# A change to a kernel

A Trainium2 kernel in raw Bass. Each change is traced through the code before it is run; then its result is given, and at the end why.

## The inputs

From the reference program:

~~~python
kernel_name = 'mk_xattn_seq_d2_seqx_r8_e36e69'
~~~

The reference program's inputs, by name, type and shape:

~~~text
x: float32 [64, 128, 128]
ctx_1024: float32 [64, 77, 128]
mask_Bx1xSxS2_fk0: float32 [64, 1, 128, 77]
L0_xattn_Wq: float32 [128, 128]
L0_xattn_bq: float32 [128]
L0_xattn_Wk: float32 [128, 128]
L0_xattn_bk: float32 [128]
L0_xattn_Wv: float32 [128, 128]
L0_xattn_bv: float32 [128]
L0_xattn_Wo: float32 [128, 128]
L0_xattn_bo: float32 [128]
L0_xattn_gamma: float32 [128]
L0_xattn_beta: float32 [128]
L1_xattn_attn_norm_w: float32 [128]
L1_xattn_to_qkv_w: float32 [128, 3072]
L1_xattn_to_out_w: float32 [1024, 128]
L1_xattn_persist_mem: float32 [16, 16, 64]
L1_xattn_mem_pool_norm_w: float32 [128]
L1_xattn_to_mem_tokens_w: float32 [128, 128]
L1_xattn_ff_norm_w: float32 [128]
L1_xattn_ff_w1: float32 [128, 682]
L1_xattn_ff_b1: float32 [682]
L1_xattn_ff_w2: float32 [341, 128]
L1_xattn_ff_b2: float32 [128]
~~~

## The kernel

This version passes the check below. Parts that the changes do not touch are left out, as marked.

~~~python
from contextlib import ExitStack
from functools import partial
import numpy as np
import concourse.bass as bass
from concourse import mybir
ALU = mybir.AluOpType
ACT = mybir.ActivationFunctionType
F32 = mybir.dt.float32
BF16 = mybir.dt.bfloat16
F32R = mybir.dt.float32r
AX_X = mybir.AxisListType.X
B, S, D = 64, 128, 128
S2 = 77
H = 16
HD0 = D // H
GROUP = 4
DH = 64
INNER = H * DH
PAIRS = H // 2
SEG = 64
NSEG = S // SEG
NPM, NM = 16, 16
PRE = 1 + NPM
VROW = HD0 * GROUP + HD0
KEYS = SEG + PRE
VW = DH + 1
DFF = 341
FCH = 3
FROWS = [128, 128, DFF - 256]
LN_EPS, RMS_EPS = 1e-5, 1.1920929e-07
CLAMP = 50.0
BANK = 512
NEG = -1e30
CHUNKS = 4
QK = ("q0", "k0", "q1", "k1")
def banks(ctx, nc, psum, stage, first_bank, n_banks, tasks, same_bank=()):
    names = [t[0] for t in tasks]
    steps_on = [n > 0 and name not in same_bank for n, name in enumerate(names)]
    place = [sum(steps_on[:n + 1]) % n_banks for n in range(len(names))]
    fills = [ctx.enter_context(nc.semaphore(f"{stage}_bank{first_bank + n}_filled")) for n in range(n_banks)]
    def in_bank_of(task):
        n = names.index(task)
        users = [m for m in range(len(names)) if place[m] == place[n]]
        return users, users.index(n)
    def at(task):
        return psum[:, first_bank + place[names.index(task)], :]
    def fill(task):
        return fills[place[names.index(task)]]
    def is_filled(task, seq):
        users, position = in_bank_of(task)
        return fill(task), seq * len(users) + (position + 1)
    def is_free(task, seq):
        users, position = in_bank_of(task)
        _, read, k, per_seq = tasks[users[position - 1]]
        if position > 0:
            return read, seq * per_seq + k
        return read, 0 if first(seq) else seq * per_seq + (k - per_seq)
    return at, fill, is_filled, is_free
def steps(semaphore, *names):
    return semaphore, lambda name, seq: seq * len(names) + (names.index(name) + 1)
def wait(eng, signal_count):
    signal, count = signal_count
    if not (isinstance(count, int) and count <= 0):
        eng.wait_ge(signal, count)
def passed(eng, signal):
    eng.sem_inc(signal, 1)
def first(seq):
    return isinstance(seq, int) and seq == 0
def build(nc, seq_pack, mask_t, ctx_in, cross_pack, cols_pack, rows_pack, to_qkv_w, to_out_w, persist_mem, to_mem_tokens_w, ff_w1, ff_w2,
          c_rope, c_tables, c_select, out):
    with ExitStack() as ctx:
        def sb(name, shape, dt=F32):
            return ctx.enter_context(nc.sbuf_tensor(name, shape, dt))
        def sem(name):
            return ctx.enter_context(nc.semaphore(name))
        psum = ctx.enter_context(nc.psum_tensor("psum", [128, 8, BANK], F32))
        memv_dram = nc.dram_tensor("memv_dram", (B, INNER), F32, kind="Internal").ap()
        cross_w = sb("cross_w", [128, 5 * D + GROUP])
        wq, wk, wv, wo, ident = (cross_w[:, D * n:D * (n + 1)] for n in range(5))
# ... lines 80 to 86 left out
        BQ, BK, BV, NW, PW, FW = range(6)
# ... lines 88 to 96 left out
        shift_b = sb("shift_b", [128, S], BF16)
        seq_in = sb("seq_in", [128, S + S2 + D])
        xT, ctxT, x_sb = seq_in[:, 0:S], seq_in[:, S:S + S2], seq_in[:, S + S2:]
        maskT = sb("maskT", [S2, S])
        wT = sb("wT", [S2, S])
        xb = sb("xb", [S, D])
        q0T = sb("q0T", [D, S])
        k0T = sb("k0T", [D, S2])
        kmask = sb("kmask", [D, GROUP, S2])
        v0 = sb("v0", [S2, GROUP, GROUP * VROW])
        ones0 = sb("ones0", [S2, GROUP * VROW])
        z0 = sb("z0", [S2, H, S])
        rden0 = sb("rden0", [128, S])
        c0T = sb("c0T", [D, S])
        r0 = sb("r0", [S, D])
        t0g = sb("t0g", [S, D])
        y = sb("y", [S, D])
        ysq = sb("ysq", [S, D])
        xn = sb("xn", [S, D])
        st0 = sb("st0", [S, 16])
        bn0 = sb("bn0", [S, 6])
        y_keep = sb("y_keep", [S, D])
# ... lines 119 to 124 left out
        vall = [sb(f"vall{s}", [KEYS, H * VW]) for s in range(NSEG)]
# ... lines 126 to 136 left out
        half_gate = sb("half_gate", [128, FCH, S])
        tanh_gate = sb("tanh_gate", [128, FCH, S])
# ... lines 139 to 142 left out
        HALF = (S2 + 1) // 2
# ... lines 144 to 162 left out
        zeros_step = sem("zeros_step")
        zeros_set = sem("zeros_set")
# ... lines 165 to 170 left out
        inputs_in = sem("inputs_in")
        wT_ready = sem("wT_ready")
        xb_ready = sem("xb_ready")
        k0_ready = sem("k0_ready")
        qkv0_ready = sem("qkv0_ready")
        kmask_ready = sem("kmask_ready")
        z_ready = sem("z_ready")
        clip_ready = sem("clip_ready")
        exp0_ready = sem("exp0_ready")
        c0T_ready = sem("c0T_ready")
        var0_ready, rstd0_ready = sem("var0_ready"), sem("rstd0_ready")
        ms0_ready, rms0_ready = sem("ms0_ready"), sem("rms0_ready")
        ms1_ready, rms1_ready = sem("ms1_ready"), sem("rms1_ready")
        centred_ready = sem("centred_ready")
        r_ready = sem("r_ready")
        xn_ready = sem("xn_ready")
        cross_step = sem("cross_step")
        ykeep_ready = sem("ykeep_ready")
        xnT_lo_ready = sem("xnT_lo_ready")
# ... lines 190 to 208 left out
        x1b_ready = sem("x1b_ready")
        gate_ready = sem("gate_ready")
        sT_ready = sem("sT_ready")
        tanh_step = sem("tanh_step")
        silu_ready = sem("silu_ready")
        out_ready = sem("out_ready")
        out_stored = sem("out_stored")
        cross_at, cross_fill, cross_filled, cross_free = banks(ctx, nc, psum, "cross", 0, 2, [
            ("qkv", qkv0_ready, 1, 1), *[(f"score{t}", z_ready, t + 1, 4) for t in range(4)],
            ("pv", c0T_ready, 1, 1), ("wo", r_ready, 1, 1)])
        self_at, self_fill, self_filled, self_free = banks(ctx, nc, psum, "self", 2, 4, [
            ("xnT", xnT_lo_ready, 1, 1), ("q0", rope_ready, 1, 4), ("k0", rope_ready, 2, 4), ("v0", v_ready, 1, 2),
            ("q1", rope_ready, 3, 4), ("k1", rope_ready, 4, 4),
            *[(f"{name}T", q_ready if name[0] == "q" else k_ready, int(name[1]) + 1, 2) for name in QK],
            ("v1", v_ready, 2, 2),
            *[(f"max{t}", max_ready, t + 1, 4) for t in range(4)],
            *[(f"score{t}", probs_ready, t + 1, 4) for t in range(4)],
            *[(f"pv{t}", o_ready, t + 1, 4) for t in range(4)]])
        ff_at, ff_fill, ff_filled, ff_free = banks(ctx, nc, psum, "ff", 6, 2, [
# ... lines 228 to 230 left out
        cross_steps = steps(cross_step, "rden0", "bn", "mean", "y")
# ... lines 232 to 240 left out
        CROSS_WEIGHTS_IN, WEIGHTS_IN = 16 * len(cross_loads), 16 * len(weight_loads)
        chunk = [slice(HALF * k // CHUNKS, HALF * (k + 1) // CHUNKS) for k in range(CHUNKS)]
        def columns(name):
            lo = INNER * (name[0] == "k") + BANK * int(name[1])
            return slice(lo, lo + BANK)
        block = ctx.enter_context(nc.Block())
        def pipeline(eng, body, rest_of_setup=lambda: None):
            body(0, None, None)
            rest_of_setup()
            body(1, 0, None)
            body(2, 1, 0)
            with eng.Fori(1, B - 2) as i:
                body(i + 2, i + 1, i)
            body(None, B - 1, B - 2)
            body(None, None, B - 1)
        @block.sync
        def _(sp):
            for dst, src in cross_loads:
                sp.dma_start(dst, src).then_inc(cross_w_in, 16)
            def rest_of_setup():
                sp.dma_start(wqkv[:], to_qkv_w).then_inc(wqkv_in, 16)
                for k, tokens in enumerate(chunk):
                    for half in range(2):
                        n = min(tokens.stop, S2 - HALF * half) - tokens.start
                        lo = HALF * half + tokens.start
                        sp.dma_start(ctx_all[B * half:B * (half + 1), tokens.start:tokens.start + n, :],
                                     ctx_in[:, lo:lo + n, :]).then_inc(ctx_all_in[k], 16)
                for dst, src in weight_loads:
                    sp.dma_start(dst, src).then_inc(w_in, 16)
                sp.wait_ge(zeros_set, 3)
                for s in range(NSEG):
                    sp.dma_start(vall[s][SEG + 1:KEYS, 0:H * VW].rearrange("n (h w) -> n h w", h=H)[:, :, 0:DH],
                                 persist_mem.rearrange("h n d -> n h d")).then_inc(pm_v_in, 16)
            def store(f):
                sp.wait_ge(out_ready, f + 1)
                passed(sp, sp_passed)
                sp.dma_start(out[bass.ds(f, 1), :, :].rearrange("b s d -> (b s) d"), out_sb[:]).then_inc(out_stored, 16)
            def body(c, a, f):
                if c is not None:
                    if not first(c):
                        wait(sp, cross_filled("qkv", c - 1))
                        passed(sp, sp_passed)
                    wait(sp, (xb_ready, c))
                    passed(sp, sp_passed)
                    wait(sp, (wT_ready, c))
                    passed(sp, sp_passed)
                    sp.dma_start(seq_in[:], seq_pack[bass.ds(c, 1), :, :].rearrange("b p n -> (b p) n")).then_inc(inputs_in, 16)
                    sp.dma_start(maskT[:], mask_t[bass.ds(c, 1), :, :].rearrange("b k s -> (b k) s")).then_inc(inputs_in, 16)
                if a is not None:
                    if first(a):
                        sp.wait_ge(setup_act, 4)
                        sp.dma_start(memv_dram, memv[:]).then_inc(memv_stored, 16)
                        sp.wait_ge(memv_stored, 16)
                    else:
                        wait(sp, self_filled("pv3", a - 1))
                        passed(sp, sp_passed)
                    for s in range(NSEG):
                        sp.dma_start(vall[s][SEG:SEG + 1, 0:H * VW].rearrange("n (h w) -> n h w", h=H)[:, :, 0:DH],
                                     memv_dram[bass.ds(a, 1), :].rearrange("b (h d) -> b h d", h=H)).then_inc(memv_in, 16)
                if f is not None and not first(f):
                    store(f - 1)
            pipeline(sp, body, rest_of_setup)
            store(B - 1)
            sp.wait_ge(out_stored, 16 * B)
        @block.gpsimd
        def _(pool):
            nc.gpsimd.memset(nhalf[:], -0.5).then_inc(nhalf_set, 1)
            for t in (v0, ones0, *vall, half_gate, tanh_gate):
                nc.gpsimd.memset(t[:], 0.0).then_inc(zeros_step, 1)
            pool.wait_ge(zeros_step, 6)
            nc.gpsimd.memset(ones0[:].rearrange("k (r w) -> k r w", r=GROUP)[:, :, 0:HD0], 1.0).then_inc(zeros_set, 1)
            for s in range(NSEG):
                nc.gpsimd.memset(vall[s][:, 0:H * VW].rearrange("n (h w) -> n h w", h=H)[:, :, DH:VW], 1.0).then_inc(zeros_step, 1)
            pool.wait_ge(zeros_step, 8)
            for s in range(NSEG):
                mem_col = vall[s][SEG:SEG + 1, 0:H * VW].rearrange("n (h w) -> n h w", h=H)[:, :, DH:VW]
                nc.gpsimd.memset(mem_col, float(NM)).then_inc(zeros_set, 1)
            pool.wait_ge(setup_dve, 1)
            def body(c, a, f):
                def rotated(name):
                    pool.wait_ge(rope_ready, a * 4 + (QK.index(name) + 1))
                    sl = columns(name)
                    nc.gpsimd.tensor_tensor(ra[:, sl], ra[:, sl], rb[:, sl], ALU.add).then_inc(rot_ready, 1)
                def clamped(t):
                    lim = CLAMP * float(HD0) ** 0.5
                    zt = z0[:, 4 * t:4 * t + 4, :]
                    pool.wait_ge(z_ready, c * 4 + (t + 1))
                    passed(pool, pool_passed)
                    nc.gpsimd.tensor_scalar(zt, zt, lim, -lim, ALU.min, ALU.max).then_inc(clip_ready, 1)
                if c is not None:
                    pool.wait_ge(k0_ready, c + 1)
                    nc.gpsimd.tensor_tensor(kmask[:], headmask.unsqueeze(2).broadcast_to([D, GROUP, S2]),
                                            k0T[:].unsqueeze(1).broadcast_to([D, GROUP, S2]), ALU.mult).then_inc(kmask_ready, 1)
                if f is not None:
                    pool.wait_ge(ms1_ready, f + 1)
                    nc.gpsimd.tensor_tensor(st1[:, 2:3], st1[:, 0:1], nhalf[:], ALU.pow).then_inc(rms1_ready, 1)
                if a is not None:
                    if first(a):
                        pool.wait_ge(setup_dve, 4)
                        nc.gpsimd.tensor_tensor(pool_st[:, 1:2], pool_st[:, 0:1], nhalf[0:B, :], ALU.pow).then_inc(setup_pool, 1)
                    rotated("q0")
                    rotated("k0")
                if c is not None:
                    clamped(0)
                    clamped(1)
                if a is not None:
                    rotated("q1")
                    rotated("k1")
                if c is not None:
                    clamped(2)
                    clamped(3)
                if a is not None:
                    if first(a):
                        pool.wait_ge(setup_act, 3)
                    else:
                        wait(pool, self_filled("score3", a - 1))
                    mk = memk[:, bass.ds(a, 1), :].rearrange("p b c -> p c b").unsqueeze(2).broadcast_to([128, PAIRS, NSEG, 1])
                    nc.gpsimd.tensor_copy(kall[:, :, :, SEG:SEG + 1], mk).then_inc(memk_ready, 1)
                if f is not None:
                    pool.wait_ge(gate_ready, f + 1)
                    wait(pool, (sT_ready, f))
                    nc.gpsimd.tensor_tensor(ug[:], tanh_gate[:], half_gate[:], ALU.mult).then_inc(tanh_step, 1)
                    pool.wait_ge(tanh_step, f + 1)
                    nc.gpsimd.tensor_tensor(ug[:], ug[:], half_gate[:], ALU.add).then_inc(silu_ready, 1)
                if c is not None:
                    pool.wait_ge(inputs_in, c * 32 + 32)
                    wait(pool, (xn_ready, c))
                    nc.gpsimd.tensor_tensor(xb[:], x_sb[:], bo_rep[:], ALU.add).then_inc(xb_ready, 1)
                    if first(c):
                        pool.wait_ge(wqkv_hi_ready, 1)
                        nc.gpsimd.tensor_tensor(wqkv_lo[:], wqkv[:], wqkv_hi[:].bitcast(F32), ALU.subtract).then_inc(wqkv_lo_ready, 1)
                if a is not None:
                    pool.wait_ge(xn_ready, a + 1)
                    wait(pool, (x1_ready, a))
                    passed(pool, pool_passed)
                    nc.gpsimd.tensor_scalar(y_keep[:], y[:], 1.0, 0.0, ALU.mult, ALU.add).then_inc(ykeep_ready, 1)
                if f is not None:
                    pool.wait_ge(x1_ready, f + 1)
                    wait(pool, (out_ready, f))
                    nc.gpsimd.tensor_tensor(x1b[:], x1[:], b2_rep[:], ALU.add).then_inc(x1b_ready, 1)
                if c is not None:
                    pool.wait_ge(var0_ready, c + 1)
                    nc.gpsimd.tensor_tensor(st0[:, 3:4], st0[:, 2:3], nhalf[:], ALU.pow).then_inc(rstd0_ready, 1)
                    pool.wait_ge(ms0_ready, c + 1)
                    nc.gpsimd.tensor_tensor(st0[:, 6:7], st0[:, 4:5], nhalf[:], ALU.pow).then_inc(rms0_ready, 1)
            pipeline(pool, body)
        @block.scalar
        def _(act):
            copy = lambda out, in_, **k: nc.scalar.activation(out, in_, ACT.Copy, **k)
            bank = lambda n: psum[:, n, :]
            act.wait_ge(nhalf_set, 1)
            nc.scalar.activation(table_in[:], nhalf[0:1, :], ACT.Exp)
            act.wait_ge(cross_w_in, CROSS_WEIGHTS_IN)
            act.wait_ge(setup_dve, 1)
            act.wait_ge(zeros_set, 3)
            def rest_of_setup():
                act.wait_ge(w_in, WEIGHTS_IN)
                for n in range(FCH):
                    nc.scalar.mul(half_bg[0:FROWS[n], n:n + 1], ff_bias[0:FROWS[n], 1, n:n + 1], 0.5)
            def memory_tokens():
                act.wait_ge(setup_pe, 3)
                copy(pool_nT[:], bank(6)[:, 0:B], scale=cols[:, PW:PW + 1]).then_inc(setup_act, 1)
                act.wait_ge(setup_pe, 4)
                copy(memT[:], bank(7)[:, 0:B]).then_inc(setup_act, 1)
                act.wait_ge(setup_pe, 5)
                copy(memk[:].rearrange("p b c -> p c b"), bank(6).rearrange("p (c b) -> p c b", c=PAIRS))
                copy(memv[:, 0:BANK], bank(7)[0:B, :], scale=float(NM)).then_inc(setup_act, 1)
                act.wait_ge(setup_pe, 6)
                copy(memv[:, BANK:2 * BANK], bank(6)[0:B, :], scale=float(NM))
                pk = bank(7)[:, 0:PAIRS * NPM].rearrange("p (c n) -> p c n", c=PAIRS)
                for s in range(NSEG):
                    last = copy(kall[:, :, s, SEG + 1:KEYS], pk)
                last.then_inc(setup_act, 1)
            def body(c, a, f):
                def values(t):
                    wait(act, self_filled(f"v{t}", a))
                    for s in range(NSEG):
                        dst = vall[s][0:SEG, VW * 8 * t:VW * 8 * (t + 1)].rearrange("n (h w) -> n h w", h=8)[:, :, 0:DH]
                        last = copy(dst, self_at(f"v{t}")[SEG * s:SEG * (s + 1), :].rearrange("n (h d) -> n h d", h=8))
                    last.then_inc(v_ready, 1)
                def turned(t):
                    wait(act, self_filled(f"q{t}T", a))
                    copy(qT[:, 4 * t:4 * t + 4, :].rearrange("p c i -> p (c i)"), self_at(f"q{t}T")).then_inc(q_ready, 1)
                def heads(t):
                    wait(act, ff_filled(f"oT{t}", f))
                    copy(oT[:, 4 * t:4 * t + 4, :].rearrange("p c s -> p (c s)"), ff_at(f"oT{t}")).then_inc(oT_ready, 1)
                def exp_cross(t):
                    act.wait_ge(clip_ready, c * 4 + (t + 1))
                    zt = z0[:, 4 * t:4 * t + 4, :]
                    nc.scalar.activation(zt, zt, ACT.Exp, scale=float(HD0) ** -0.5).then_inc(exp0_ready, 1)
                if a is not None:
                    wait(act, self_filled("xnT", a))
                    copy(xnT_hi[:], self_at("xnT")[:, 0:S], scale=cols[:, NW:NW + 1]).then_inc(xnT_hi_ready, 1)
                if f is not None:
                    heads(0)
                    heads(1)
                if c is not None:
                    wait(act, cross_filled("qkv", c))
                    p = cross_at("qkv")
                    wait(act, (kmask_ready, c))
                    nc.scalar.activation(k0T[:], p[:, S:S + S2], ACT.Identity, bias=cols[:, BK:BK + 1]).then_inc(k0_ready, 1)
                    nc.scalar.activation(q0T[:], p[:, 0:S], ACT.Identity, bias=cols[:, BQ:BQ + 1])
                    copy(v0[:].rearrange("k g (r w) -> k g r w", r=GROUP)[:, :, :, 0:HD0],
                         p[0:S2, 256:384].rearrange("k (g r d) -> k g r d", g=GROUP, r=GROUP)).then_inc(qkv0_ready, 1)
                if f is not None:
                    wait(act, ff_filled("hnT", f))
                    copy(hnT[:], ff_at("hnT")[:, 0:S], scale=cols[:, FW:FW + 1]).then_inc(hnT_ready, 1)
                if c is not None:
                    act.wait_ge(inputs_in, c * 32 + 32)
                    wait(act, (z_ready, c * 4))
                    copy(wT[:], maskT[:], scale=0.5, bias=0.5).then_inc(wT_ready, 1)
                if c is not None and first(c):
                    act.wait_ge(wqkv_in, 16)
                    copy(wqkv_hi[:], wqkv[:]).then_inc(wqkv_hi_ready, 1)
                if a is not None:
                    if first(a):
                        memory_tokens()
                    values(0)
                if f is not None:
                    wait(act, ff_filled("gate", f))
                    for n in range(FCH):
                        m = FROWS[n]
                        for dst, function in ((tanh_gate, ACT.Tanh), (half_gate, ACT.Identity)):
                            last = nc.scalar.activation(dst[0:m, n, :], ff_at("gate")[0:m, S * n:S * (n + 1)], function,
                                                        scale=0.5, bias=half_bg[0:m, n:n + 1])
                    last.then_inc(gate_ready, 1)
                if a is not None:
                    turned(0)
                if c is not None:
                    exp_cross(0)
                    for t in range(1, 4):
                        exp_cross(t)
                if a is not None:
                    turned(1)
                    values(1)
                    act.wait_ge(shift_filled, a + 1)
                    copy(shift_b[0:2 * H, :], shift_at[0:2 * H, :]).then_inc(shift_ready, 1)
                    for t in range(4):
                        wait(act, self_filled(f"score{t}", a))
                        nc.scalar.activation(probs[:, 4 * t:4 * t + 4, :].rearrange("k n i -> k (n i)"),
                                             self_at(f"score{t}")[0:KEYS, :], ACT.Exp, scale=float(DH) ** -0.5).then_inc(probs_ready, 1)
            pipeline(act, body, rest_of_setup)
        @block.vector
        def _(dve):
            V = nc.vector
            def then(ins, steps_of, name, seq):
                semaphore, done = steps_of
                ins.then_inc(semaphore, 1)
                wait(dve, (semaphore, done(name, seq)))
            dve.wait_ge(cross_w_in, CROSS_WEIGHTS_IN)
            dve.wait_ge(setup_pe, 1)
            V.tensor_tensor(bo_rep[:], psum[:, 2, 256:256 + D], bo_rep[:], ALU.add).then_inc(setup_dve, 1)
            dve.wait_ge(zeros_set, 3)
            V.memset(ctx_all[B:2 * B, S2 - HALF:HALF, :], 0.0).then_inc(ctx_sums_step, 1)
            dve.wait_ge(ctx_sums_step, 1)
            def sum_tokens(k):
                dve.wait_ge(ctx_all_in[k], 32)
                V.reduce_sum(ctx_sums[:, k, :], ctx_all[:, chunk[k], :].rearrange("p s d -> p d s"), AX_X).then_inc(ctx_sums_step, 1)
            sum_tokens(0)
            sum_tokens(1)
            def rest_of_setup():
                sum_tokens(3)
                dve.wait_ge(ctx_sums_step, CHUNKS + 1)
                V.reduce_sum(ctx_sums[:, CHUNKS, :], ctx_sums[:, 0:CHUNKS, :].rearrange("p s d -> p d s"), AX_X).then_inc(setup_dve, 1)
                dve.wait_ge(w_in, WEIGHTS_IN)
            def context_means():
                dve.wait_ge(setup_pe, 2)
                V.tensor_scalar(pool_n[:, 0, :], psum[0:B, 7, 0:D], 1.0 / S2, None, ALU.mult).then_inc(setup_dve, 1)
                dve.wait_ge(setup_dve, 3)
                V.tensor_tensor_reduce(out=pool_n[:, 1, :], in0=pool_n[:, 0, :], in1=pool_n[:, 0, :], scale=1.0 / D, scalar=RMS_EPS,
                                       op0=ALU.mult, op1=ALU.add, accum_out=pool_st[:, 0:1]).then_inc(setup_dve, 1)
            def normalised_means():
                dve.wait_ge(setup_pool, 1)
                V.tensor_scalar(pool_n[:, 2, :], pool_n[:, 0, :], pool_st[:, 1:2], None, ALU.mult).then_inc(setup_dve, 1)
            def cast_tables():
                V.tensor_copy(ident_b[:], ident[:])
                V.tensor_copy(causal_b[:], stage2[:, 0:SEG])
                V.tensor_copy(shift_b[:], stage2[:, 2 * SEG:2 * SEG + S])
                V.tensor_copy(select_b[:].rearrange("p n k -> p (n k)"), stage[:]).then_inc(consts_cast, 1)
            def body(c, a, f):
                def rotary(name):
                    wait(dve, self_filled(name, a))
                    sl = columns(name)
                    p = self_at(name).rearrange("n (h d) -> n h d", h=8)
                    V.tensor_tensor(ra[:, sl].rearrange("n (h d) -> n h d", h=8), p,
                                    rope[:, 0, :].unsqueeze(1).broadcast_to([S, 8, DH]), ALU.mult)
                    p = self_at(name).rearrange("n (h e t) -> n h e t", h=8, t=2)[:, :, :, ::-1]
                    V.tensor_tensor(rb[:, sl].rearrange("n (h e t) -> n h e t", h=8, t=2), p,
                                    rope[:, 1, :].rearrange("n (e t) -> n e t", t=2).unsqueeze(1).broadcast_to([S, 8, DH // 2, 2]),
                                    ALU.mult).then_inc(rope_ready, 1)
                def masked(t):
                    wait(dve, cross_filled(f"score{t}", c))
                    V.tensor_tensor(z0[:, 4 * t:4 * t + 4, :], cross_at(f"score{t}")[0:S2, :].rearrange("k (h q) -> k h q", h=4),
                                    wT[:].unsqueeze(1).broadcast_to([S2, 4, S]), ALU.mult).then_inc(z_ready, 1)
                def context_sums():
                    wait(dve, cross_filled("pv", c))
                    V.reciprocal(rden0[:], cross_at("pv")[:, S:2 * S]).then_inc(cross_step, 1)
                def context():
                    wait(dve, (cross_step, cross_steps[1]("rden0", c)))
                    V.tensor_tensor(c0T[:], cross_at("pv")[:, 0:S], rden0[:], ALU.mult).then_inc(c0T_ready, 1)
                def normalised(t):
                    wait(dve, self_filled(f"pv{t}", a))
                    p = self_at(f"pv{t}")[:, 0:4 * VW].rearrange("n (h w) -> n h w", h=4)
                    then(V.reciprocal(rden1[:, 4 * t:4 * t + 4].unsqueeze(2), p[:, :, DH:VW]), self_steps, f"rden{t}", a)
                    V.tensor_tensor(o[:].rearrange("i (f n h) d -> i f h n d", f=2, h=2)[:, t // 2, t % 2, :, :], p[:, :, 0:DH],
                                    rden1[:, 4 * t:4 * t + 4].unsqueeze(2).broadcast_to([S, 4, DH]), ALU.mult).then_inc(o_ready, 1)
                if a is not None:
                    dve.wait_ge(xnT_hi_ready, a + 1)
                    V.scalar_tensor_tensor(out=xnT_lo[:], in0=self_at("xnT")[:, 0:S], scalar=cols[:, NW:NW + 1],
                                           in1=xnT_hi[:].bitcast(F32), op0=ALU.mult, op1=ALU.subtract).then_inc(xnT_lo_ready, 1)
                    rotary("q0")
                    if first(a):
# ... lines 553 to 565 left out
                if f is not None:
                    if not first(f):
                        wait(dve, ff_filled("hnT", f - 1))
                    dve.wait_ge(rms1_ready, f + 1)
                    V.tensor_scalar(hn[:], x1[:], st1[:, 2:3], None, ALU.mult).then_inc(hn_ready, 1)
                if a is not None:
                    rotary("q1")
# ... lines 573 to 577 left out
                    for t in range(4):
                        masked(t)
                    if first(c):
                        sum_tokens(2)
                if a is not None:
                    for t in range(2):
                        wait(dve, self_filled(f"k{t}T", a))
                        V.tensor_copy(kall[:, 4 * t:4 * t + 4, :, 0:SEG],
                                      self_at(f"k{t}T").rearrange("p (c s j) -> p c s j", c=4, s=NSEG)).then_inc(k_ready, 1)
                if a is not None:
                    for t in range(4):
                        wait(dve, self_filled(f"max{t}", a))
                        V.reduce_max(mx[:, 4 * t:4 * t + 4], self_at(f"max{t}")[:, 0:4 * KEYS].rearrange("i (n k) -> i n k", n=4),
                                     AX_X).then_inc(max_ready, 1)
                    dve.wait_ge(max_ready, a * 4 + 4)
                    then(V.tensor_scalar(mt[:, 0, :], mx[:], -1.0, None, ALU.mult), self_steps, "hi", a)
                    V.scalar_tensor_tensor(out=mt[:, 1, :], in0=mx[:], scalar=-1.0, in1=mt[:, 0, :],
                                           op0=ALU.mult, op1=ALU.subtract).then_inc(mt_ready, 1)
                if c is not None:
                    context_sums()
                    context()
                if f is not None:
                    wait(dve, ff_filled("lin", f))
                    dve.wait_ge(silu_ready, f + 1)
                    for n in range(FCH):
                        m = FROWS[n]
                        last = V.scalar_tensor_tensor(out=sT[0:m, n, :], in0=ff_at("lin")[0:m, S * n:S * (n + 1)],
                                                      scalar=ff_bias[0:m, 0, n:n + 1], in1=ug[0:m, n, :], op0=ALU.add, op1=ALU.mult)
                    last.then_inc(sT_ready, 1)
                if c is not None:
                    wait(dve, cross_filled("wo", c))
                    dve.wait_ge(xb_ready, c + 1)
                    V.tensor_tensor(r0[:], cross_at("wo")[:, 0:D], xb[:], ALU.add).then_inc(r_ready, 1)
                    dve.wait_ge(r_ready, c + 1)
                    then(V.bn_stats(bn0[:], r0[:]), cross_steps, "bn", c)
                    passed(dve, dve_passed)
                    then(V.bn_aggr(st0[:, 0:2], bn0[:]), cross_steps, "mean", c)
                    V.tensor_scalar(st0[:, 2:3], st0[:, 1:2], LN_EPS, None, ALU.add).then_inc(var0_ready, 1)
                    V.scalar_tensor_tensor(out=t0g[:], in0=r0[:], scalar=st0[:, 0:1], in1=ga_rep[:],
                                           op0=ALU.subtract, op1=ALU.mult).then_inc(centred_ready, 1)
                if c is not None:
                    wait(dve, (ykeep_ready, c))
# ... lines 620 to 632 left out
                if c is not None:
                    if not first(c):
                        wait(dve, self_filled("xnT", c - 1))
                    dve.wait_ge(rms0_ready, c + 1)
                    V.tensor_scalar(xn[:], y[:], st0[:, 6:7], None, ALU.mult).then_inc(xn_ready, 1)
                if a is not None:
                    normalised(1)
# ... lines 640 to 643 left out
        def _(pe):
            mm = partial(nc.tensor.matmul, start=True, stop=True, skip_group_check=True)
            bank = lambda n: psum[:, n, :]
            pe.wait_ge(cross_w_in, CROSS_WEIGHTS_IN)
            mm(bank(2)[:, 256:256 + D], cols[:, BV:BV + 1].broadcast_to([D, S]), wo[:]).then_inc(setup_pe, 1)
            def rest_of_setup():
                pe.wait_ge(w_in, WEIGHTS_IN)
                pe.wait_ge(wqkv_lo_ready, 1)
            def context_means():
                pe.wait_ge(setup_dve, 2)
                mm(bank(7)[0:B, 0:D], stage2[:, SEG:2 * SEG], ctx_sums[:, CHUNKS, :]).then_inc(setup_pe, 1)
            def memory_tokens():
                pe.wait_ge(setup_dve, 5)
                nc.tensor.transpose(bank(6)[:, 0:B], pool_n[:, 2, :], ident[0:B, 0:B]).then_inc(setup_pe, 1)
                pe.wait_ge(setup_act, 1)
                mm(bank(7)[:, 0:B], wmem[:], pool_nT[:]).then_inc(setup_pe, 1)
                pe.wait_ge(setup_act, 2)
                for n in range(PAIRS):
                    mm(bank(6)[:, B * n:B * (n + 1)], wqkv[:, INNER + 128 * n:INNER + 128 * (n + 1)], memT[:])
                mm(bank(7)[0:B, :], memT[:], wqkv[:, 2 * INNER:2 * INNER + BANK]).then_inc(setup_pe, 1)
                pe.wait_ge(setup_act, 3)
                mm(bank(6)[0:B, :], memT[:], wqkv[:, 2 * INNER + BANK:3 * INNER])
                for n in range(PAIRS):
                    last = nc.tensor.transpose(bank(7)[:, NPM * n:NPM * (n + 1)], pm_sb[:, 128 * n:128 * (n + 1)], ident[0:NPM, 0:NPM])
                last.then_inc(setup_pe, 1)
            q_upper = qT[:].bitcast(BF16).rearrange("p c (i t) -> p c i t", t=2)[:, :, :, 1]
            k_upper = kall[:].bitcast(BF16).rearrange("p c s (k t) -> p c s k t", t=2)[:, :, :, :, 1]
            def body(c, a, f):
                def project(name):
                    lo = INNER * "qkv".index(name[0]) + BANK * int(name[1])
                    wait(pe, self_free(name, a))
                    w = slice(lo, lo + BANK)
                    mm(self_at(name), xnT_hi[:], wqkv_hi[:, w], stop=False)
                    mm(self_at(name), xnT_hi[:], wqkv_lo[:, w], start=False, stop=False)
                    mm(self_at(name), xnT_lo[:], wqkv_hi[:, w], start=False).then_inc(self_fill(name), 1)
                def cross_scores(*groups):
                    for g in groups:
                        wait(pe, cross_free(f"score{g}", c))
                    for r in range(GROUP):
                        for g in groups:
                            rows = slice(32 * g, 32 * (g + 1))
                            last = mm(cross_at(f"score{g}")[0:S2, S * r:S * (r + 1)], kmask[rows, r, :], q0T[rows, :], start=r == 0)
                            if r == GROUP - 1:
                                last.then_inc(cross_fill(f"score{g}"), 1)
                def weigh_cross(*groups):
                    for r in range(GROUP):
                        window = slice(32 * r, 32 * (r + 1))
                        for g in groups:
                            mm(cross_at("pv")[32 * g:32 * (g + 1), 0:S], v0[:, g, window], z0[:, 4 * g + r, :], start=r == 0)
                        for g in groups:
                            last = mm(cross_at("pv")[32 * g:32 * (g + 1), S:2 * S], ones0[:, window], z0[:, 4 * g + r, :], start=False)
                    return last
                def turn(name):
                    wait(pe, self_free(f"{name}T", a))
                    pe.wait_ge(rot_ready, a * 4 + (QK.index(name) + 1))
                    lo = columns(name).start
                    for n in range(4):
                        last = nc.tensor.transpose(self_at(f"{name}T")[:, 128 * n:128 * (n + 1)],
                                                   ra[:, lo + 128 * n:lo + 128 * (n + 1)], ident[:])
                    last.then_inc(self_fill(f"{name}T"), 1)
                def maxima(half):
                    if half == 1:
                        wait(pe, self_free("max3", a))
                    for t in (2 * half, 2 * half + 1):
                        p = self_at(f"max{t}")[:, 0:4 * KEYS].rearrange("i (n k) -> i n k", n=4)
                        mm(p[:, :, 0:SEG], ident_b[:], causal_b[:].unsqueeze(1).broadcast_to([128, 4, SEG]), stop=False)
                    for n in range(4):
                        for h in range(2):
                            t, dims = 2 * half + h, slice(DH * h, DH * (h + 1))
                            for s in range(NSEG):
                                queries = slice(SEG * s, SEG * (s + 1))
                                last = mm(self_at(f"max{t}")[queries, KEYS * n:KEYS * (n + 1)], q_upper[dims, 4 * half + n, queries],
                                          k_upper[dims, 4 * half + n, s, :], start=False)
                            if n == 3:
                                last.then_inc(self_fill(f"max{t}"), 1)
                def scores(half):
                    wait(pe, self_free(f"score{2 * half + 1}", a))
                    for n in range(4):
                        for s in range(NSEG):
                            for h in range(2):
                                t, dims = 2 * half + h, slice(DH * h, DH * (h + 1))
                                mm(self_at(f"score{t}")[0:KEYS, S * n + SEG * s:S * n + SEG * (s + 1)], kall[dims, 4 * half + n, s, :],
                                   qT[dims, 4 * half + n, SEG * s:SEG * (s + 1)], start=n == 0 and s == 0, stop=False)
                def less_maxima(t):
                    for n in range(4):
                        last = mm(self_at(f"score{t}")[0:KEYS, S * n:S * (n + 1)], select_b[:, 4 * t + n, :], shift_b[:], start=False)
                    last.then_inc(self_fill(f"score{t}"), 1)
                def weigh(t):
                    for n in range(4):
                        for s in range(NSEG):
                            w = VW * head_of(t, n)
                            last = mm(self_at(f"pv{t}")[SEG * s:SEG * (s + 1), VW * n:VW * (n + 1)],
                                      probs[:, 4 * t + n, SEG * s:SEG * (s + 1)], vall[s][:, w:w + VW])
                    last.then_inc(self_fill(f"pv{t}"), 1)
                def turn_heads(t):
                    wait(pe, ff_free(f"oT{t}", f))
                    pe.wait_ge(o_ready, f * 4 + (2 * t + 2))
                    for n in range(4):
                        pair = 4 * t + n
                        last = nc.tensor.transpose(ff_at(f"oT{t}")[:, 128 * n:128 * (n + 1)],
                                                   o[:, 2 * pair:2 * pair + 2, :].rearrange("n h d -> n (h d)"), ident[:])
                    last.then_inc(ff_fill(f"oT{t}"), 1)
# ... lines 746 to 765 left out
                if f is not None:
                    wait(pe, ff_free("out", f))
                    for n in range(PAIRS):
                        if n % 4 == 0:
                            pe.wait_ge(oT_ready, f * 2 + (n // 4 + 1))
                        last = mm(ff_at("out")[:, 0:D], oT[:, n, :], wout[:, n, :], start=n == 0, stop=n == PAIRS - 1)
                    last.then_inc(ff_fill("out"), 1)
                if a is not None:
                    project("k0")
# ... lines 775 to 779 left out
                if f is not None:
                    wait(pe, ff_free("hnT", f))
                    pe.wait_ge(hn_ready, f + 1)
                    nc.tensor.transpose(ff_at("hnT")[:, 0:S], hn[:], ident[:]).then_inc(ff_fill("hnT"), 1)
                if c is not None:
                    pe.wait_ge(qkv0_ready, c + 1)
                    pe.wait_ge(kmask_ready, c + 1)
                    cross_scores(0, 1)
                if f is not None:
                    pe.wait_ge(hnT_ready, f + 1)
                    for name, part in (("gate", 1), ("lin", 0)):
                        wait(pe, ff_free(name, f))
                        for n in range(FCH):
                            lo = DFF * part + 128 * n
                            last = mm(ff_at(name)[0:FROWS[n], S * n:S * (n + 1)], w1[:, lo:lo + FROWS[n]], hnT[:])
                        last.then_inc(ff_fill(name), 1)
                if a is not None:
                    turn("q0")
                    turn("k0")
                if c is not None:
                    cross_scores(2, 3)
                if a is not None:
                    turn("q1")
                    project("v1")
                    turn("k1")
                if c is not None:
                    wait(pe, cross_free("pv", c))
                    pe.wait_ge(exp0_ready, c * 4 + 2)
                    weigh_cross(0, 1)
                    pe.wait_ge(exp0_ready, c * 4 + 4)
                    weigh_cross(2, 3).then_inc(cross_fill("pv"), 1)
                if a is not None:
                    if first(a):
                        pe.wait_ge(setup_act, 4)
                        pe.wait_ge(consts_cast, 1)
                    pe.wait_ge(q_ready, a * 2 + 2)
                    pe.wait_ge(k_ready, a * 2 + 2)
                    pe.wait_ge(memk_ready, a + 1)
                    maxima(0)
                    maxima(1)
                    scores(0)
                    if f is not None:
                        pe.wait_ge(gate_ready, f + 1)
                    pe.wait_ge(mt_ready, a + 1)
                    mm(shift_at[0:2 * H, :], mt[:].rearrange("i p h -> i (p h)"), ident_b[:]).then_inc(shift_filled, 1)
                    scores(1)
                    pe.wait_ge(shift_ready, a + 1)
                if c is not None:
                    pe.wait_ge(c0T_ready, c + 1)
                    mm(cross_at("wo")[:, 0:D], c0T[:], wo[:]).then_inc(cross_fill("wo"), 1)
                if a is not None:
                    for t in range(4):
                        less_maxima(t)
                if f is not None:
                    wait(pe, ff_free("down", f))
                    pe.wait_ge(sT_ready, f + 1)
                    for n in range(FCH):
                        m = FROWS[n]
                        last = mm(ff_at("down")[:, 0:D], sT[0:m, n, :], w2[0:m, n, :], start=n == 0, stop=n == FCH - 1)
                    last.then_inc(ff_fill("down"), 1)
                if a is not None:
                    if first(a):
                        pe.wait_ge(pm_v_in, 16 * NSEG)
                    pe.wait_ge(v_ready, a * 2 + 2)
                    pe.wait_ge(memv_in, a * 32 + 32)
# ... lines 845 to 853 left out
def constants():
# ... lines 855 to 862 left out
    stack = np.tile(np.eye(SEG), (2, 1)).astype(f)
    causal = np.tile(np.where(i[None, :] > i[:, None], NEG, 0.0), (2, 1)).astype(f)
    shift = np.tile(np.concatenate([np.zeros((64, SEG)), np.where(i[:, None] > i[None, :], NEG, 0.0)]), (1, NSEG)).astype(f)
# ... lines 866 to 891 left out
def kernel(**inputs):
    import concourse.bacc as bacc
    from concourse.bass_utils import run_bass_kernel_spmd
    nc = bacc.Bacc("TRN2", target_bir_lowering=False, num_devices=1)
    arrays, args = {}, []
    for n, value in enumerate(layout(inputs)):
        value = np.ascontiguousarray(value)
        arrays[f"in_{n}"] = value
        args.append(nc.dram_tensor(f"in_{n}", value.shape, mybir.dt.from_np(value.dtype), kind="ExternalInput").ap())
    out = nc.dram_tensor("out", (B, S, D), F32, kind="ExternalOutput").ap()
    build(nc, *args, out)
    return run_bass_kernel_spmd(nc, [arrays], core_ids=[0]).results[0]["out"]
~~~

## The check

Each version is built for the chip and then run in the instruction-level simulator with its race detector on. The run must end, and the outputs must be finite and agree with the reference within bounds. A version can fail by a data race, a semaphore race, a deadlock, NaN or inf, wrong values, a read of memory that it has not written, or a refusal by the build. The simulator fills memory that was never written with NaN and refuses most reads of bytes that still belong to an earlier tile.

## Change 1, to the kernel above

~~~diff
--- before.py
+++ after.py
@@ -21,7 +21,7 @@
 NSEG = S // SEG
 NPM, NM = 16, 16
 PRE = 1 + NPM
-VROW = HD0 * GROUP + HD0
+VROW = HD0 + 1
 KEYS = SEG + PRE
 VW = DH + 1
 DFF = 341
@@ -103,10 +103,10 @@
         q0T = sb("q0T", [D, S])
         k0T = sb("k0T", [D, S2])
         kmask = sb("kmask", [D, GROUP, S2])
-        v0 = sb("v0", [S2, GROUP, GROUP * VROW])
-        ones0 = sb("ones0", [S2, GROUP * VROW])
+        v0 = sb("v0", [S2, H, VROW])
         z0 = sb("z0", [S2, H, S])
-        rden0 = sb("rden0", [128, S])
+        rden0 = sb("rden0", [S, H])
+        c0 = sb("c0", [S, D])
         c0T = sb("c0T", [D, S])
         r0 = sb("r0", [S, D])
         t0g = sb("t0g", [S, D])
@@ -177,6 +177,7 @@
         z_ready = sem("z_ready")
         clip_ready = sem("clip_ready")
         exp0_ready = sem("exp0_ready")
+        c0_ready = sem("c0_ready")
         c0T_ready = sem("c0T_ready")
         var0_ready, rstd0_ready = sem("var0_ready"), sem("rstd0_ready")
         ms0_ready, rms0_ready = sem("ms0_ready"), sem("rms0_ready")
@@ -215,7 +216,7 @@
         out_stored = sem("out_stored")
         cross_at, cross_fill, cross_filled, cross_free = banks(ctx, nc, psum, "cross", 0, 2, [
             ("qkv", qkv0_ready, 1, 1), *[(f"score{t}", z_ready, t + 1, 4) for t in range(4)],
-            ("pv", c0T_ready, 1, 1), ("wo", r_ready, 1, 1)])
+            ("pv", c0_ready, 1, 1), ("c0T", c0T_ready, 1, 1), ("wo", r_ready, 1, 1)])
         self_at, self_fill, self_filled, self_free = banks(ctx, nc, psum, "self", 2, 4, [
             ("xnT", xnT_lo_ready, 1, 1), ("q0", rope_ready, 1, 4), ("k0", rope_ready, 2, 4), ("v0", v_ready, 1, 2),
             ("q1", rope_ready, 3, 4), ("k1", rope_ready, 4, 4),
@@ -305,13 +306,13 @@
         @block.gpsimd
         def _(pool):
             nc.gpsimd.memset(nhalf[:], -0.5).then_inc(nhalf_set, 1)
-            for t in (v0, ones0, *vall, half_gate, tanh_gate):
+            for t in (*vall, half_gate, tanh_gate):
                 nc.gpsimd.memset(t[:], 0.0).then_inc(zeros_step, 1)
-            pool.wait_ge(zeros_step, 6)
-            nc.gpsimd.memset(ones0[:].rearrange("k (r w) -> k r w", r=GROUP)[:, :, 0:HD0], 1.0).then_inc(zeros_set, 1)
+            nc.gpsimd.memset(v0[:], 1.0).then_inc(zeros_set, 1)
+            pool.wait_ge(zeros_step, 4)
             for s in range(NSEG):
                 nc.gpsimd.memset(vall[s][:, 0:H * VW].rearrange("n (h w) -> n h w", h=H)[:, :, DH:VW], 1.0).then_inc(zeros_step, 1)
-            pool.wait_ge(zeros_step, 8)
+            pool.wait_ge(zeros_step, 6)
             for s in range(NSEG):
                 mem_col = vall[s][SEG:SEG + 1, 0:H * VW].rearrange("n (h w) -> n h w", h=H)[:, :, DH:VW]
                 nc.gpsimd.memset(mem_col, float(NM)).then_inc(zeros_set, 1)
@@ -338,17 +339,11 @@
                     if first(a):
                         pool.wait_ge(setup_dve, 4)
                         nc.gpsimd.tensor_tensor(pool_st[:, 1:2], pool_st[:, 0:1], nhalf[0:B, :], ALU.pow).then_inc(setup_pool, 1)
-                    rotated("q0")
-                    rotated("k0")
-                if c is not None:
-                    clamped(0)
-                    clamped(1)
-                if a is not None:
-                    rotated("q1")
-                    rotated("k1")
-                if c is not None:
-                    clamped(2)
-                    clamped(3)
+                    for name in QK:
+                        rotated(name)
+                if c is not None:
+                    for t in range(4):
+                        clamped(t)
                 if a is not None:
                     if first(a):
                         pool.wait_ge(setup_act, 3)
@@ -440,8 +435,7 @@
                     wait(act, (kmask_ready, c))
                     nc.scalar.activation(k0T[:], p[:, S:S + S2], ACT.Identity, bias=cols[:, BK:BK + 1]).then_inc(k0_ready, 1)
                     nc.scalar.activation(q0T[:], p[:, 0:S], ACT.Identity, bias=cols[:, BQ:BQ + 1])
-                    copy(v0[:].rearrange("k g (r w) -> k g r w", r=GROUP)[:, :, :, 0:HD0],
-                         p[0:S2, 256:384].rearrange("k (g r d) -> k g r d", g=GROUP, r=GROUP)).then_inc(qkv0_ready, 1)
+                    copy(v0[:, :, 0:HD0], p[0:S2, 256:384].rearrange("k (h d) -> k h d", h=H)).then_inc(qkv0_ready, 1)
                 if f is not None:
                     wait(act, ff_filled("hnT", f))
                     copy(hnT[:], ff_at("hnT")[:, 0:S], scale=cols[:, FW:FW + 1]).then_inc(hnT_ready, 1)
@@ -473,6 +467,10 @@
                 if a is not None:
                     turned(1)
                     values(1)
+                if c is not None:
+                    wait(act, cross_filled("c0T", c))
+                    copy(c0T[:], cross_at("c0T")[:, 0:S]).then_inc(c0T_ready, 1)
+                if a is not None:
                     act.wait_ge(shift_filled, a + 1)
                     copy(shift_b[0:2 * H, :], shift_at[0:2 * H, :]).then_inc(shift_ready, 1)
                     for t in range(4):
@@ -532,12 +530,14 @@
                     wait(dve, cross_filled(f"score{t}", c))
                     V.tensor_tensor(z0[:, 4 * t:4 * t + 4, :], cross_at(f"score{t}")[0:S2, :].rearrange("k (h q) -> k h q", h=4),
                                     wT[:].unsqueeze(1).broadcast_to([S2, 4, S]), ALU.mult).then_inc(z_ready, 1)
-                def context_sums():
+                def context():
                     wait(dve, cross_filled("pv", c))
-                    V.reciprocal(rden0[:], cross_at("pv")[:, S:2 * S]).then_inc(cross_step, 1)
-                def context():
-                    wait(dve, (cross_step, cross_steps[1]("rden0", c)))
-                    V.tensor_tensor(c0T[:], cross_at("pv")[:, 0:S], rden0[:], ALU.mult).then_inc(c0T_ready, 1)
+                    p = cross_at("pv")[:, 0:H * VROW].rearrange("n (h w) -> n h w", h=H)
+                    then(V.reciprocal(rden0[:].unsqueeze(2), p[:, :, HD0:VROW]), cross_steps, "rden0", c)
+                    if not first(c):
+                        wait(dve, cross_filled("c0T", c - 1))
+                    V.tensor_tensor(c0[:].rearrange("n (h d) -> n h d", h=H), p[:, :, 0:HD0],
+                                    rden0[:].unsqueeze(2).broadcast_to([S, H, HD0]), ALU.mult).then_inc(c0_ready, 1)
                 def normalised(t):
                     wait(dve, self_filled(f"pv{t}", a))
                     p = self_at(f"pv{t}")[:, 0:4 * VW].rearrange("n (h w) -> n h w", h=4)
@@ -584,6 +584,8 @@
                         wait(dve, self_filled(f"k{t}T", a))
                         V.tensor_copy(kall[:, 4 * t:4 * t + 4, :, 0:SEG],
                                       self_at(f"k{t}T").rearrange("p (c s j) -> p c s j", c=4, s=NSEG)).then_inc(k_ready, 1)
+                if c is not None:
+                    context()
                 if a is not None:
                     for t in range(4):
                         wait(dve, self_filled(f"max{t}", a))
@@ -593,9 +595,6 @@
                     then(V.tensor_scalar(mt[:, 0, :], mx[:], -1.0, None, ALU.mult), self_steps, "hi", a)
                     V.scalar_tensor_tensor(out=mt[:, 1, :], in0=mx[:], scalar=-1.0, in1=mt[:, 0, :],
                                            op0=ALU.mult, op1=ALU.subtract).then_inc(mt_ready, 1)
-                if c is not None:
-                    context_sums()
-                    context()
                 if f is not None:
                     wait(dve, ff_filled("lin", f))
                     dve.wait_ge(silu_ready, f + 1)
@@ -685,13 +684,11 @@
                             last = mm(cross_at(f"score{g}")[0:S2, S * r:S * (r + 1)], kmask[rows, r, :], q0T[rows, :], start=r == 0)
                             if r == GROUP - 1:
                                 last.then_inc(cross_fill(f"score{g}"), 1)
-                def weigh_cross(*groups):
+                def weigh_cross(g):
                     for r in range(GROUP):
-                        window = slice(32 * r, 32 * (r + 1))
-                        for g in groups:
-                            mm(cross_at("pv")[32 * g:32 * (g + 1), 0:S], v0[:, g, window], z0[:, 4 * g + r, :], start=r == 0)
-                        for g in groups:
-                            last = mm(cross_at("pv")[32 * g:32 * (g + 1), S:2 * S], ones0[:, window], z0[:, 4 * g + r, :], start=False)
+                        for s in range(NSEG):
+                            h, tokens = GROUP * g + r, slice(SEG * s, SEG * (s + 1))
+                            last = mm(cross_at("pv")[tokens, VROW * h:VROW * (h + 1)], z0[:, h, tokens], v0[:, h, :])
                     return last
                 def turn(name):
                     wait(pe, self_free(f"{name}T", a))
@@ -804,10 +801,10 @@
                     turn("k1")
                 if c is not None:
                     wait(pe, cross_free("pv", c))
-                    pe.wait_ge(exp0_ready, c * 4 + 2)
-                    weigh_cross(0, 1)
-                    pe.wait_ge(exp0_ready, c * 4 + 4)
-                    weigh_cross(2, 3).then_inc(cross_fill("pv"), 1)
+                    for g in range(4):
+                        pe.wait_ge(exp0_ready, c * 4 + (g + 1))
+                        last = weigh_cross(g)
+                    last.then_inc(cross_fill("pv"), 1)
                 if a is not None:
                     if first(a):
                         pe.wait_ge(setup_act, 4)
@@ -817,6 +814,10 @@
                     pe.wait_ge(memk_ready, a + 1)
                     maxima(0)
                     maxima(1)
+                if c is not None:
+                    wait(pe, cross_free("c0T", c))
+                    nc.tensor.transpose(cross_at("c0T")[:, 0:S], c0[:], ident[:]).then_inc(cross_fill("c0T"), 1)
+                if a is not None:
                     scores(0)
                     if f is not None:
                         pe.wait_ge(gate_ready, f + 1)
~~~

### Trace

1. Hunks in order.
- `VROW` goes from 40 to `HD0 + 1` = 9.
- `v0` becomes [77, 16, 9], `ones0` is removed, `rden0` becomes [128, 16], and `c0` [128, 128] is new.
- Semaphore `c0_ready` is new.
- The cross bank list gets "pv" read by `c0_ready`, plus a new task "c0T" read by `c0T_ready`.
- Pool setup memsets: fewer zeroed tensors, `v0` filled with 1.0, waits 6 and 8 become 4 and 6.
- Pool body: four `rotated`, then four `clamped`.
- ACT: `v0` copied by head; new copy of PSUM task "c0T" into `c0T`.
- DVE: `context` rewritten to write `c0`, and moved before the `max` reductions.
- PE: `weigh_cross(g)` rewritten, pv loop over g, new transpose of `c0` between `maxima` and `scores(0)`.

2. Setup counts. `zeros_step` receives 2 (`vall`) + `half_gate` + `tanh_gate` = 4, so `wait_ge(zeros_step, 4)` is met. The two DH-column memsets take it to 6, so the next wait is met. `zeros_set` receives one from `v0` and two from `mem_col`, total 3; ACT, DVE and SP wait for 3, the full total. Column 8 of every `v0` head stays 1.0, because ACT writes only `[:, :, 0:HD0]` and does so after `act.wait_ge(zeros_set, 3)`. The count closes.

3. Bank placement. The names are qkv, score0, score1, score2, score3, pv, c0T, wo. `same_bank` is empty, so place = (n+1) mod 2: qkv 1, score0 0, score1 1, score2 0, score3 1, pv 0, c0T 1, wo 0. Bank 1 order is qkv, score1, score3, c0T; bank 0 order is score0, score2, pv, wo. Each bank has four fills per sequence, and the printed PE order agrees with the list: scores 0 and 1, scores 2 and 3, pv, c0T, wo. For c=0, c0T fills bank 1 to 4; for c=5, to 24; for c=63, to 256. The filled waits match.

4. `weigh_cross(g)`. The stationary operand `z0[:, h, tokens]` is [77, 64], the moving operand `v0[:, h, :]` is [77, 9], and the output is 64 partitions by 9 columns in one bank. Columns end at 9 × 16 = 144, inside 512. Start partitions are 0 and 64. Does `start=True` on every matmul spoil a neighbour? The PSUM page of the Trainium skill says that the flag clears bits, not data. No matmul here accumulates, so the values stand. The last matmul carries the fill; the skill states that matmuls complete in program order. `exp0_ready` waits go 1, 2, 3, 4 at c=0 and match h = 4g..4g+3.

5. DVE `context`. It waits for pv filled; the reciprocal of column 8 goes to `rden0[:].unsqueeze(2)` [128,16,1], and `then(...)` waits for `cross_step` "rden0". The multiply has one PSUM input, `p[:, :, 0:HD0]`, and one SBUF input, and its output is fp32. The operands are legal. For c > 0 it waits for `cross_filled("c0T", c - 1)`, so the overwrite of `c0` follows the previous transpose. `cross_step` is still incremented once for "rden0" and precedes "bn".

6. Who orders the new read of `c0`? The only write is the multiply ending `.then_inc(c0_ready, 1)` on DVE. The read on PE is
`wait(pe, cross_free("c0T", c))`
`nc.tensor.transpose(cross_at("c0T")[:, 0:S], c0[:], ident[:])`.
`is_free("c0T", c)` takes `users[position - 1]`. In bank 1, c0T is at position 3 and the user before it is score3, so the wait is `z_ready >= c*4 + 4`. That is not `c0_ready`. The task whose predecessor is pv is wo, in bank 0.

7. Could another wait order it? At c=0, `body(0, None, None)`, a and f are None. PE issues `weigh_cross(0..3)`, skips `maxima`, and reaches the transpose. `z_ready` is already 4, because exp needed clip, which needed all four `z_ready` counts. The transpose is thus free to go right behind the pv matmuls. DVE meanwhile waits for the fill of the last pv matmul, runs a reciprocal, waits for it, and only then writes `c0`. Nothing makes PE wait for DVE, so the transpose reads `c0` before its first write.

8. A middle trip, c=5, a=4. Between pv and the transpose PE waits for `q_ready` and `memk_ready` (ACT and pool), `k_ready >= a*2+2`, and `self_free("max3", a)`. In the self list max3 has place 3, behind v1, so that wait is `v_ready`, an ACT count. `k_ready` is incremented by DVE before `context()` in its program. The max reductions follow `context()`, but their count `max_ready` is first used by the score tasks, in `scores(0)` after the transpose. No wait covers `c0_ready`, so the race is present on every printed trip.

9. Does the write meet the read in the other direction at c=0? `if not first(c)` skips the wait, which names only the previous transpose, and no other wait of DVE before the multiply covers this one, so the multiply and the transpose touch `c0` with no order either way. The read could also show NaN from unwritten bytes, but it is the same unordered pair.

10. The wo matmul. Its printed wait is `c0T_ready >= c+1`. That count now comes from ACT, after the transpose, and the transpose does not depend on `c0_ready`. The wo matmul writes bank 0 columns 0:128, while DVE may still be reading `p` in bank 0 columns 0:144. This is a second unordered pair, and a possible PSUM collision of the kind the skill warns of between a TensorE write and a VectorE read in one bank.

11. Remaining places. The ACT copy of c0T waits for its fill. The rewrite of `c0T` at c+1 comes after a later transpose on PE, behind the earlier wo matmul in program order. `cross_free("qkv", c+1)` would name `c0T_ready`; its use lies in left-out lines. Pool reordering: `rotated("q1")` and `rotated("k1")` need `rope_ready`; the printed `rotary("q1")` precedes `masked`, while k1's place is left out. ACT reaches c0T after `values(1)`, and PE reaches the transpose after `v_ready`; no cycle shows.

12. Weighing. Deadlock, build refusal and counting faults were not found. The unordered write and read of `c0` occurs already at c=0, on any schedule, since no path leads from `c0_ready` to the transpose. The NaN that the early read could carry is a consequence of that missing order, and it is the main rival outcome. The forecast is that the race detector reports a data race between the DVE write of `c0` and the PE transpose.

Verdict before the run: it fails with a data race (chance of passing: 3 in 100).

### Result

The version failed with a data race.

~~~text
RaceCondition: Single-core race (core 0)
WRITE(c0) without proper synchronization with prior op READ(c0) which is PE instruction #53, but this WRITE is only synchronized with PE instructions through #52.
Prior Instruction I-1251 :  PE Matmult wait:S[z_ready]>=4 out=[dt.float32@psum_set:[[4096, 128], [1, 128]]] in=[dt.float32@cross_w_set+512:[[644, 128], [1, 128]], dt.float32@c0_set:[[128, 128], [1, 128]]] start_tensor_calc=True stop_tensor_calc=True is_transpose=True tile_size=(128, 128) tile_position=(0, 0)  update:S[cross_bank0_filled]++1
Current Instruction I-726 : DVE TensorTensor wait:S[cross_step]>=1 out=[dt.float32@c0_set:[[128, 128], [1, 128]]] in=[dt.float32@psum_set+512:[[4096, 128], [9, 16], [1, 8]], dt.float32@rden0_set:[[16, 128], [1, 16], [0, 8]]] op=AluOpType.mult  update:S[c0_ready]++1
~~~

## Trying a fix

Step 6 found this fault: the transpose reading `c0`, PE instruction #53, waits only for `z_ready` >= 4. DVE's write I-726 is synchronized with PE only through #52. A repair must make PE wait for `c0_ready`, `c + 1`, there; that also orders the `pv` reads before `wo`.

~~~diff
--- before.py
+++ after.py
@@ -817,4 +817,5 @@
                 if c is not None:
                     wait(pe, cross_free("c0T", c))
+                    pe.wait_ge(c0_ready, c + 1)
                     nc.tensor.transpose(cross_at("c0T")[:, 0:S], c0[:], ident[:]).then_inc(cross_fill("c0T"), 1)
                 if a is not None:
~~~

DVE adds one to `c0_ready` per sequence, so `c + 1` names the write just made. PE has issued `pv` and both k turns before this wait, and `context()` needs nothing later, so no cycle shows. The next increment needs the next `pv`, which follows the wait. The `wo` matmul then follows the last read of `pv`. The main risk is a second fault in left-out lines that count waits on the cross banks. Chance of passing: 88 in 100.

The patched version passed the check.

The run confirms that the added wait suffices in the simulator; the patched version was not run on a chip. It cures the fault: PE now waits for the multiply that writes `c0`. It does not newly hold `scores(0)`, which comes next on the trips that have `a`: `self_free("score1", a)` waits for `max_ready` >= `a * 4 + 2`, and DVE runs the max reductions after `context()`.

## Why change 1 failed

A wait that frees the output bank of a PSUM task does not by itself cover the operand that the task reads from SBUF: it names the reader of the bank's previous task, which need not be the producer of the operand. The rule comes from the code of `is_free`, and the architecture page of the Trainium skill states that engines run in parallel and synchronise only through semaphores. Before the change DVE wrote `c0T` itself, and `pe.wait_ge(c0T_ready, c + 1)` stood before its reader, the wo matmul. A chip would be harmed: the transpose could take unwritten bytes at c = 0 and the previous sequence's context later. That is not run.

The trace in hindsight. The forecast was right. Step 6 decided it, by working out which semaphore `cross_free("c0T", c)` yields, and step 7 fixed the order at c = 0.

Step 3 has the bank numbers swapped, and steps 6 and 10 repeat them. `steps_on` is False for the first name, so place is n mod 2: qkv, score1, score3 and c0T share bank 0, and score0, score2, pv and wo share bank 1. The message agrees, with `cross_bank0_filled` on the transpose and `psum_set+512` as the input of the multiply. Step 8 makes the same slip in the self list: max3 has place 2, not 3, though v1 is still the task before it there. The grouping and the order within each bank are right, so the waits that the trace derived stand.

Step 10's second fault, the wo matmul against the DVE read of pv in bank 1, is open in the failing version at c = 0. Step 10 does not mention that on later trips `pe.wait_ge(mt_ready, a + 1)` stands before wo, and DVE increments `mt_ready` after `context()`. The patched version lacks the fault at c = 0 too, because `c0_ready` now precedes the transpose, `c0T_ready` and wo. Step 11 left `cross_free("qkv", c+1)` and the place of k1's `rotary` to unseen lines; the passing run shows no deadlock or race there.

To carry over. When a new PSUM task is added through a helper that waits for its bank to be free, work out which semaphore that wait names, and check separately that a wait covers the producer of the new operand in SBUF.
